# A change to a kernel

A Trainium2 kernel in raw Bass. Each change is traced through the code before it is run; then its result is given, and at the end why.

## The inputs

The reference program's inputs, by name, type and shape:

~~~text
x: float32 [32, 64, 128]
ctx_1024: float32 [32, 64, 128]
L0_xattn_Wq: float32 [128, 128]
L0_xattn_bq: float32 [128]
L0_xattn_Wk: float32 [128, 128]
L0_xattn_bk: float32 [128]
L0_xattn_Wv: float32 [128, 128]
L0_xattn_bv: float32 [128]
L0_xattn_Wo: float32 [128, 128]
L0_xattn_bo: float32 [128]
L0_ffn_w_gate: float32 [128, 8]
L0_ffn_w_g: float32 [8, 128, 176]
L0_ffn_w_u: float32 [8, 128, 176]
L0_ffn_w_d: float32 [8, 176, 128]
L1_xattn_Wq: float32 [128, 128]
L1_xattn_bq: float32 [128]
L1_xattn_Wk: float32 [128, 128]
L1_xattn_bk: float32 [128]
L1_xattn_Wv: float32 [128, 128]
L1_xattn_bv: float32 [128]
L1_xattn_Wo: float32 [128, 128]
L1_xattn_bo: float32 [128]
L1_ffn_gate_w: float32 [128, 8]
L1_ffn_W1: float32 [8, 128, 512]
L1_ffn_b1: float32 [8, 512]
L1_ffn_W2: float32 [8, 512, 128]
L1_ffn_b2: float32 [8, 128]
~~~

## The kernel

This version passes the check below. Parts that the changes do not touch are left out, as marked.

~~~python
import itertools
from contextlib import ExitStack
import numpy as np
import concourse.bass as bass
from concourse import mybir
F32 = mybir.dt.float32
F16 = mybir.dt.float16
BF16 = mybir.dt.bfloat16
U32 = mybir.dt.uint32
ALU = mybir.AluOpType
ACT = mybir.ActivationFunctionType
AX = mybir.AxisListType
P = 128
SEQ = 64
PER_TILE = P // SEQ
D = 128
HEADS = 16
HD = D // HEADS
PAIRS = HEADS // 2
QUADS = 4
QUAD = HEADS // QUADS
HALF = HEADS * SEQ // 2
VW = HD + 1
EXPERTS = 8
# ... lines 25 to 28 left out
STEPS1 = M1 // P
# ... lines 30 to 32 left out
G = 4
EPS = 1e-5
WSCALE = 1024.0
# ... lines 36 to 48 stand in the diff
        eng.wait_ge(sem, value)
def build(nc, a, out):
    tokens = a["x"].shape[0] * a["x"].shape[1]
    TILES = tokens // P
    GROUPS = TILES // G
    GT = G * P
    with ExitStack() as ctx:
        def sb(name, shape, dt):
            return ctx.enter_context(nc.sbuf_tensor(name, shape, dt))
        def sems(names, suffix=""):
            return {n: ctx.enter_context(nc.semaphore(n + suffix)) for n in names.split()}
        x = sb("x_res", [P, TILES, D], F32)
        mv = sb("mean_var", [P, TILES, 2], F32)
        rstd = sb("rstd", [P, TILES], F32)
# ... lines 63 to 69 stand in the diff
        ident = sb("ident", [P, P], F32)
        ident16 = sb("ident16", [P, P], F16)
        iota8 = sb("iota8", [P, EXPERTS], F32)
        expert_rows = sb("expert_rows", [P, HID0], F16)
        two_rows = sb("two_rows", [P, P], F16)
# ... lines 75 to 91 left out
        b2_rows = sb("b2_rows", [P, EXPERTS, D], F16)
        before16 = sb("before16", [P, P], F16)
# ... lines 94 to 106 stand in the diff
        keys = sb("keys", [P, 2, QUAD, tokens], F16)
        q_T = sb("q_T", [P, 2, tokens], F16)
# ... lines 109 to 113 left out
        rows32 = w0_words[:, 0:TILES * ROW].rearrange("p (t r) -> p t r", r=ROW)
        slots32 = w0_words[:, TILES * ROW:(TILES + 2 * LOADS) * ROW].rearrange("p (m h r) -> p m h r", m=LOADS, r=ROW)
        w12_flat = sb("w12", [P, 2 * 2 * EXPERTS * M1], F16)
        w12 = w12_flat[:, :].rearrange("p (i c n) -> p i c n", i=2, c=8)
        w1 = w12[:, :, 0:4, :].rearrange("p i c (e f) -> p i (c e) f", f=M1)
# ... lines 119 to 130 stand in the diff
        def carve(shape, dt):
            n = int(np.prod(shape)) * (4 if dt == F32 else 2) // 4
            ap = area[:, used[0]:used[0] + n]
            used[0] += n
            assert used[0] <= 13136, used
            if dt != F32:
                ap = ap.bitcast(dt)
            names = "abcd"[:len(shape)]
            if len(shape) > 1:
                ap = ap.rearrange(f"p ({' '.join(names)}) -> p {' '.join(names)}", **dict(zip(names[1:], shape[1:])))
            return ap
# ... lines 142 to 156 left out
        act_f = carve([4, GT], F32)
# ... lines 158 to 173 left out
        comb16 = carve([TILES, P], F16)
        comb_end = used[0]
        used[0] = comb_words
        pick = carve([TILES, 2, EXPERTS], F32)
        chosen16 = carve([TILES, EXPERTS], F16)
        ranked = carve([4, EXPERTS], F32)
        picked = carve([4, 2, EXPERTS], F32)
# ... lines 181 to 191 stand in the diff
        xT_now = fx[:, 0, 0:2 * P].rearrange("p (n k) -> p n k", n=2)
        xs_T = fx[:, 1, :].bitcast(F16).rearrange("p (m i k) -> p m i k", m=2, i=2)
        hid1 = area[:, 2048:6144].bitcast(F16).rearrange("p (n i k) -> p n i k", n=8, i=2)
        ys = [part[:, n, :, :] for part in (area[:, 6144:7168].rearrange("p (n h d) -> p n h d", n=4, h=2),
                                            fx[:, 2:4, :].rearrange("p g (m h d) -> p (g m) h d", m=2, h=2)) for n in range(4)]
        ps = ctx.enter_context(nc.psum_tensor("ps", [P, 8, 512], F32))
        half_bank = [ps[:, b, :].bitcast(F16) for b in range(8)]
        m_bank = ps[:, 7, 2 * P:2 * P + P // 2].bitcast(BF16)
        PARTS = ((0, 4), (4, 8), (8, 12), (12, 15), (15, 16))
        part_bank = (0, 1, 2, 3, 5)
        POOL_ROWS = 12
        s = sems("ld_x0 ld_x1 ld_x2 ld_x3 ld_c0 ld_c1 ld_c2 ld_c3 ld_w0 ld_w1 ld_k ld_s col_ps cols ids ones wt_ps wt_hi wt_lo ct_ps ct_hi ct_lo "
                 "small_hi small_lo zero st agg ag rs out_d ch0_in ch_in0 ch_in1 ch_hi ch_lo init bv bo_ps bo b2")
# ... lines 205 to 211 stand in the diff
        SUM = [F[1][f"sum{n}"] for n in range(GROUPS)]
        sorted_rows = nc.dram_tensor("sorted_rows", (EXPERTS * SLOTS + ST, ROW), U32).ap()
        expert_sums = nc.dram_tensor("expert_sums", (2 * SLOTS + MT * ST, D), F32).ap()
# ... lines 215 to 222 left out
        PIECES = len(PIECE_STEPS)
        x_dram = a["x"].rearrange("b s d -> (b s) d").rearrange("(t p) d -> p t d", p=P)
# ... lines 225 to 230 stand in the diff
            return next((p for p, (t0, t1) in enumerate(SORT_PARTS) if t == t1 + 2), None)
        def part_ranked(t):
# ... lines 233 to 235 left out
        def value_parts(j, h2):
            rows = slice(64 * h2, 64 * h2 + 64)
            f = ps[rows, 4 + j % 2, :].rearrange("p (s a h v) -> p s a h v", s=4, h=2, v=HD)[:, :, :, h2, :]
            hi, lo = (vals[rows, c, 2 * j:2 * j + 2, :, :, h2, 0:HD].rearrange("p t b a v -> p (t b) a v") for c in range(2))
# ... lines 240 to 242 left out
        def _(sp):
# ... lines 244 to 253 left out
            def place_keys(l, part):
# ... lines 255 to 259 left out
                for n in range(QUADS):
                    for j in range(QUAD):
                        rows = slice(32 * n + HD * j, 32 * n + HD * j + HD)
# ... lines 263 to 279 left out
            def load_chunk(c):
                sp.dma_start(w_stage[:, c % 2, :].rearrange("p (a b) -> p a b", b=chunks[c].shape[2]),
# ... lines 282 to 285 left out
            sp.wait_ge(s["init"], 16 * 5)
            for n in range(FILLS):
# ... lines 288 to 294 stand in the diff
            for c in range(2, len(chunks)):
                sp.wait_ge(s["ch_lo"], PIECES + 2 * (c - 1))
                load_chunk(c)
            place_keys(1, 0)
            place_keys(1, 1)
# ... lines 300 to 317 stand in the diff
            for g in range(GROUPS):
                for h in range(2):
                    t0 = G * g + 2 * h
                    sp.wait_ge(q["add"], (G + 2) * g + G + h + 1)
                    sp.dma_start(out_dram[:, t0:t0 + 2, :], x[:, t0:t0 + 2, :]).then_inc(s["out_d"], 16)
            sp.wait_ge(s["out_d"], 16 * 2 * GROUPS)
        @block.scalar
        def _(act):
# ... lines 326 to 334 left out
            def keys_high(l, g):
                n = GROUPS * l + g
                act.wait_ge(KV["k_ps"], n + 1)
                nc.scalar.activation(k_T[:, 0, g * GT:(g + 1) * GT], ps[:, 2 + g % 2, :], ACT.Identity,
                                     bias=bias16[:, 3 * l + 1:3 * l + 2]).then_inc(KV["k_hi"], 1)
            def values_high(l, j):
                act.wait_ge(KV["v_ps"], 2 * GROUPS * l + j + 1)
                for h2 in range(2):
                    hi, lo, f = value_parts(j, h2)
# ... lines 344 to 349 left out
            def queries_high(l, g):
                n = GROUPS * l + g
                act.wait_ge(KV["q_ps"], n + 1)
                nc.scalar.activation(q_T[:, 0, g * GT:(g + 1) * GT], ps[:, 7, :], ACT.Identity,
                                     bias=bias16[:, 3 * l:3 * l + 1]).then_inc(KV["q_hi"], 1)
# ... lines 355 to 358 left out
            def attention(l):
                q = A
                def step(t):
# ... lines 362 to 412 left out
            def routing_high(q, p):
                t0, t1 = PARTS[p]
# ... lines 415 to 435 left out
            def experts0():
                q = F[0]
                for n in range(N0 + 1):
# ... lines 439 to 442 left out
                    if n >= 1:
                        act.wait_ge(q["gt"], n)
                        positive_wait(act, q["down"], n - 4)
                        nc.scalar.activation(hid[:, (n - 1) % 4, 0, :], gated[:, (n - 1) % 4, :], ACT.Copy).then_inc(q["hi"], 1)
                    if n % K0 in CHUNK_STEPS:
                        c = 4 * (n // K0) + CHUNK_STEPS.index(n % K0)
                        act.wait_ge((s["ch_in0"], s["ch_in1"])[c % 2], 16 * (c // 2 + 1))
                        nc.scalar.activation(w12[:, 0, c, :], w_stage[:, c % 2, :], ACT.Copy, scale=WSCALE).then_inc(s["ch_hi"], 1)
            def experts1():
                q = F[1]
# ... lines 453 to 485 stand in the diff
                act.wait_ge(q["pr"], 4)
                for g in range(GROUPS):
                    act.wait_ge(SUM[g], 32)
                    for t in range(G * g, G * g + G):
                        nc.scalar.activation(sums[:, 1, t, :], sums[:, 1, t, :], ACT.Copy, scale=prob[:, t, 1:2]).then_inc(q["wq"], 1)
# ... lines 491 to 530 left out
        def _(pool):
# ... lines 532 to 553 left out
            def attention(l):
                q = A
                def step(t):
# ... lines 557 to 568 left out
                    if alive(t + 3):
# ... lines 570 to 576 left out
                        nc.gpsimd.tensor_tensor(m_lo, m4, m_hi, ALU.subtract).then_inc(q["ml"], 1)
                    if alive(t + 1):
                        pool.wait_ge(q["p_f"], T + 2)
                        pool.wait_ge(q["p_hi"], 2 * T + 4)
# ... lines 581 to 587 stand in the diff
                    step(t)
            def scatter(t):
                q = F[1]
                if t == 0:
                    pool.wait_ge(q["tok"], 1)
                pool.wait_ge(q["place"], next(p for p, (t0, t1) in enumerate(SORT_PARTS) if t0 <= t < t1) + 1)
# ... lines 594 to 600 stand in the diff
                nc.gpsimd.tensor_scalar(b2_hi[32:33, :, :], b2_raw[32:33, :, :], WSCALE, None, ALU.mult).then_inc(s["b2"], 1)
                pool.wait_ge(s["b2"], 33)
                nc.gpsimd.tensor_scalar(b2_raw[32:33, :, :], b2_raw[32:33, :, :], WSCALE, None, ALU.mult).then_inc(s["b2"], 1)
                pool.wait_ge(s["b2"], 34)
                nc.gpsimd.tensor_tensor(b2_rows[32:33, :, :], b2_raw[32:33, :, :], b2_hi[32:33, :, :], ALU.subtract).then_inc(s["b2"], 1)
# ... lines 606 to 626 left out
                row_normalise(1, t)
            pool.wait_ge(s["init"], 16 * (5 + FILLS + 1))
# ... lines 629 to 640 stand in the diff
        def _(dve):
            def spread(t, slot):
# ... lines 643 to 713 left out
            def attention(l):
# ... lines 715 to 733 left out
                def step(t):
# ... lines 735 to 777 left out
                    if alive(t + 3):
# ... lines 779 to 781 left out
                        for h in range(2):
                            nc.vector.tensor_reduce(mx[:, v, h * hh:(h + 1) * hh], ps[:, 2 * v + h, :].rearrange("p (h k) -> p h k", k=SEQ),
                                                    axis=AX.X, op=ALU.max).then_inc(q["mx"], 1)
                    if alive(t - 1):
                        dve.wait_ge(q["y_ps"], T)
                        nc.vector.scalar_tensor_tensor(x[:, t - 1, :], ps[:, 7, P:2 * P], inv, x[:, t - 1, :], ALU.mult, ALU.add).then_inc(q["res"], 1)
# ... lines 788 to 800 left out
            rank_steps = itertools.count(1)
            def sort_step(t):
                i = part_chosen(t)
                if i is not None:
                    choose(i)
# ... lines 806 to 811 stand in the diff
                r, n = slice(t0, t1), t1 - t0
                c = 320 + EXPERTS * (t0 % 4)
                dve.wait_ge(q["lg_ps"], t1)
                nc.vector.tensor_copy(logits[:, r, :], ps[:, 7, c:c + n * EXPERTS].rearrange("p (t e) -> p t e", e=EXPERTS)).then_inc(q["lg"], 1)
                dve.wait_ge(q["lg"], i + 1)
                for t in range(t0, t1):
# ... lines 818 to 822 left out
                nc.vector.tensor_copy(rows32[:, r, D:D + 2], top_i[:, r, 0:2]).then_inc(q["rk"], 1)
# ... lines 824 to 827 left out
                nc.vector.tensor_tensor(chosen16[:, r, :], pick[:, r, 0, :], pick[:, r, 1, :], ALU.add).then_inc(q["a16"], 1)
            def locate(i):
                q = F[1]
                t0, t1 = SORT_PARTS[i]
# ... lines 832 to 836 left out
                nc.vector.tensor_tensor(bases[:, (i + 1) % 2, :], ps[:, 7, 384:392], base, ALU.add).then_inc(q["bs"], 1)
                dve.wait_ge(q["rk"], next(rank_steps))
                nc.vector.tensor_tensor(picked[:, 0:n, :, :], pick[:, r, :, :], ranked[:, 0:n, :].unsqueeze(2).broadcast_to([P, n, 2, EXPERTS]),
                                        ALU.mult).then_inc(q["rk"], 1)
                dve.wait_ge(q["rk"], next(rank_steps))
                with nc.allow_low_precision(reason="row numbers, whole and below 2 ** 15"):
                    nc.vector.tensor_reduce(place[:, r, :], picked[:, 0:n, :, :], axis=AX.X, op=ALU.add).then_inc(q["place"], 1)
                dve.wait_ge(q["place"], i + 1)
                dve.wait_ge(q["bs"], i + 1)
            def sort_rows():
# ... lines 847 to 890 stand in the diff
                nc.vector.scalar_tensor_tensor(w_out[c][:, 1, r], w_stage0[c][:, r], WSCALE, w_out[c][:, 0, r],
                                               ALU.mult, ALU.subtract).then_inc(s["ch_lo"], 1)
# ... lines 893 to 921 left out
                nc.vector.tensor_tensor(comb, one_hot[:, 0, :, :], one_hot[:, 1, :, :], ALU.add).then_inc(q["cb"], 1)
                dve.wait_ge(q["cb"], 1)
                for col in (HI_ROW, HI2_ROW):
                    nc.vector.tensor_copy(comb16[:, :, col:col + EXPERTS], comb).then_inc(q["c16"], 1)
# ... lines 926 to 929 left out
                nc.vector.tensor_copy(combT[:, 0:tokens // 2], half_bank[6]).then_inc(q["ct_d"], 1)
# ... lines 931 to 934 left out
            def rank(q, p):
                t0, t1 = PARTS[p]
# ... lines 937 to 945 left out
            def low(q, p):
                t0, t1 = PARTS[p]
# ... lines 948 to 959 left out
                    nc.vector.tensor_tensor(gated[:, n % 4, :], ps[:, 4 + n % 2, :], act_f[:, n % 4, :], ALU.mult).then_inc(q["gt"], 1)
# ... lines 961 to 982 left out
                for t in range(G):
                    mean_var(t)
# ... lines 985 to 1012 stand in the diff
                    for t in range(G * g, G * g + G):
                        nc.vector.scalar_tensor_tensor(x[:, t, :], sums[:, 0, t, :], prob[:, t, 0:1], x[:, t, :], ALU.mult, ALU.add).then_inc(q["add"], 1)
                    for h in range(2):
                        t0 = G * g + 2 * h
                        dve.wait_ge(q["add"], (G + 2) * g + G + h)
                        dve.wait_ge(q["wq"], t0 + 2)
                        nc.vector.tensor_tensor(x[:, t0:t0 + 2, :], x[:, t0:t0 + 2, :], sums[:, 1, t0:t0 + 2, :], ALU.add).then_inc(q["add"], 1)
# ... lines 1020 to 1060 left out
        def _(pe):
            def three(dst, lhs, rhs, start=True, stop=True, **kw):
                pe.matmul(dst, lhs[0], rhs[0], start=start, stop=False, **kw)
                pe.matmul(dst, lhs[0], rhs[1], start=False, stop=False, **kw)
                return pe.matmul(dst, lhs[1], rhs[0], start=False, stop=stop, **kw)
# ... lines 1066 to 1277 left out
            def routing(l):
# ... lines 1279 to 1288 left out
                for t in range(TILES):
                    c = (t % 8) * P
                    mm = pe.transpose(half_bank[6 + t // 8][:, c:c + P], comb16[:, t, :], ident16[:, :])
                    if t % 8 == 7:
                        mm.then_inc(q["ct_ps"], 1)
            def down(dst, h, w, first, last):
                for t in range(G):
                    r = slice(t * P, (t + 1) * P)
                    mm = three(dst[:, r], (h[:, 0, r], h[:, 1, r]), w, start=first and t == 0, stop=last, skip_group_check=True)
# ... lines 1298 to 1309 left out
            def experts0():
                q = F[0]
                pe.wait_ge(q["ct_d"], 1)
                for n in range(N0 + LAG0):
# ... lines 1314 to 1323 left out
                    if n >= LAG0:
                        j = n - LAG0
                        pe.wait_ge(q["lo"], j + 1)
                        g, f = divmod(j, STEPS0)
                        if f == 0 and g >= 2:
                            pe.wait_ge(q["res"], g)
                        down(ps[:, 6 + g % 2, :], hid[:, j % 4, :, :],
                             (wd[:, 0, f * P:(f + 1) * P], wd[:, 1, f * P:(f + 1) * P]), f == 0, f == STEPS0 - 1).then_inc(q["down"], 1)
# ... lines 1332 to 1385 stand in the diff
            transpose_weights(0)
            pe.wait_ge(s["ld_k"], 16 * 6)
# ... lines 1388 to 1418 left out
def constants():
    rows = np.zeros((P, HID0), np.float16)
    for r in (HI_ROW, LO_ROW):
        rows[r + np.arange(HID0) // M0, np.arange(HID0)] = 1
    two = np.zeros((P, P), np.float16)
    two[[0, 32]] = 1
# ... lines 1425 to 1437 stand in the diff
    earlier = (lane < np.arange(P)[None, :]).astype(np.float16)
    p, c = np.arange(P)[:, None], np.arange(HALF)[None, :]
    minus = -((p % 32 < 2 * QUAD) & (p // 32 % 2 == c // (HALF // 2)) & (p % QUAD == c // SEQ % QUAD)).astype(np.float16)
    return {"minus_ones": minus, "table": table, "filler": fill.reshape(P, 4 * ROW), "before16": earlier, "ident": np.eye(P, dtype=np.float32), "expert_rows": rows, "two_rows": two,
            "iota8": np.broadcast_to(np.arange(EXPERTS, dtype=np.float32), (P, EXPERTS)).copy()}
# ... lines 1443 to 1455 left out
~~~

## The check

Each version is built for the chip and then run in the instruction-level simulator with its race detector on. The run must end, and the outputs must be finite and agree with the reference within bounds. A version can fail by a data race, a semaphore race, a deadlock, NaN or inf, wrong values, a read of memory that it has not written, or a refusal by the build. The simulator fills memory that was never written with NaN and refuses most reads of bytes that still belong to an earlier tile. The race detector takes semaphore waits and drains, with what follows from them, as order. Queue order serves between TensorE's matmuls and transposes, except in the row-tile case below; on another engine it does not order a compute instruction's write after an earlier compute instruction's read, whatever the distance. It also counts as data races, when nothing orders them, two engines on one PSUM bank and 32-partition quadrant, reads included; two matmuls from different row tiles of one tiling mode into one bank and quadrant; and two Pool instructions in which different Q7 cores both read or both write the same 16 partitions, the cores being counted from each operand's start partition. A wait on an engine's compute instruction covers its earlier compute instructions. Most reads of SBUF or PSUM bytes last written under another tensor's name are refused, padding included.

## Change 1, to the kernel above

~~~diff
--- before.py
+++ after.py
@@ -36,13 +36,20 @@
 ASCALE = 16.0
 ROW = D + 4
 SLOTS = 2048
-ST = 256
-MT = 23
+ST = 128
+PAIR = 2 * ST
+EARLY = 10
+MT0 = 12
+MT1 = 28
+MT = MT0 + MT1
+NP0 = MT0 // 2
+NP = MT // 2
+LAST = NP - 1
 LOADS = 4
 OUTS = 8
 FILLS = 16
-SORT_PARTS = ((0, 4), (4, 8), (8, 10), (10, 12), (12, 14), (14, 15), (15, 16))
-TABLE = 192
+SORT_PARTS = ((0, 4), (4, 8), (8, EARLY), (EARLY, 12), (12, 14), (14, 15), (15, 16))
+TABLE = 202
 HI_ROW, LO_ROW, HI2_ROW = 0, 32, 64
 def positive_wait(eng, sem, value):
     if not isinstance(value, int) or value > 0:
@@ -63,7 +70,6 @@
         mv_now = sb("mv_now", [P, 2 * G, 2], F32)
         act_warm = sb("act_warm", [P, 2], F32)
         zero_eps = sb("zero_eps", [P, 2], F32)
-        b1_now = sb("b1_now", [P, STEPS1, MT], F32)
         minus_half = sb("minus_half", [P, 1], F32)
         stats = sb("stats", [P, 2 * G, 6], F32)
         wait_carrier = sb("wait_carrier", [P, 2], F32)
@@ -94,13 +100,13 @@
         every16 = sb("every16", [P, P], F16)
         table = sb("table", [P, TABLE], F32)
         token_id = table[:, 0:16]
-        multiples = table[:, 16:24]
-        lane = table[:, 24:25]
-        tile_id = table[:, 25:25 + MT]
-        spare_row = table[:, 48:48 + 2 * MT].rearrange("p (j h) -> p j h", h=2)
-        tile_first = table[:, 168:168 + MT]
-        upto = table[:, 96:160].rearrange("p (a b) -> p a b", b=EXPERTS)
-        first_row = table[:, 160:168]
+        multiples = table[:, 16:32]
+        lane = table[:, 32:33]
+        tile_id = table[:, 33:33 + MT1]
+        tile_first = table[:, 61:61 + MT1]
+        spare_row = table[:, 89:89 + MT].rearrange("p (j h) -> p j h", h=2)
+        upto = table[:, 129:193].rearrange("p (a b) -> p a b", b=EXPERTS)
+        first_row = table[:, 193:201]
         filler_rows = sb("filler_rows", [P, 4 * ROW], F32)
         shift = sb("shift", [P, TILES], F32)
         ctx_T = sb("ctx_T", [P, 2, tokens], F16)
@@ -119,12 +125,13 @@
         w2 = w12[:, :, 4:8, :].rearrange("p i c (e j d) -> p i (c e) j d", j=STEPS1, d=D)
         w_stage = sb("w_stage", [P, 2, 2 * M1], F32)
         b1_rows = w_stage[0:EXPERTS, 0, 0:M1]
+        b1_now = w_stage[:, 1, 0:STEPS1 * MT].rearrange("p (f j) -> p f j", f=STEPS1)
         b2_raw = q_T[0:33, :, :].rearrange("p i n -> p (i n)").bitcast(F32)[:, 0:EXPERTS * D].rearrange("p (e d) -> p e d", e=EXPERTS)
         b2_hi = q_T[0:33, 1, 0:EXPERTS * D].rearrange("p (e d) -> p e d", e=EXPERTS)
         sums = keys[:, :, :, :].rearrange("p i j k -> p (i j k)").bitcast(F32)[:, 0:2 * TILES * D].rearrange("p (c t d) -> p c t d", c=2, d=D)
         filler = filler_rows[:, :].bitcast(U32).unsqueeze(1).broadcast_to([P, 2, 4 * ROW])
-        passed = expert_rows[:, 0:2 * MT * EXPERTS].bitcast(F32).rearrange("p (t e) -> p t e", e=EXPERTS)
-        weighed = expert_rows[:, 2 * MT * EXPERTS:4 * MT * EXPERTS].bitcast(F32).rearrange("p (t e) -> p t e", e=EXPERTS)
+        passed = expert_rows[:, 0:2 * MT1 * EXPERTS].bitcast(F32).rearrange("p (t e) -> p t e", e=EXPERTS)
+        weighed = expert_rows[:, 2 * MT1 * EXPERTS:4 * MT1 * EXPERTS].bitcast(F32).rearrange("p (t e) -> p t e", e=EXPERTS)
         w_stage0 = [w12_flat[:, :].bitcast(F32)[:, n * HID0:(n + 1) * HID0] for n in range(3)]
         area = sb("area", [P, 13136], F32)
         used = [0]
@@ -181,11 +188,15 @@
         place = carve([TILES, 2], F32).bitcast(U32)
         bases = carve([2, EXPERTS], F32)
         counts, tiles_of, ends = (carve([EXPERTS], F32) for n in range(3))
-        spans = carve([EXPERTS, 8], F32)
+        spans = carve([EXPERTS, 16], F32)
+        spans8 = carve([EXPERTS, EXPERTS], F32)
+        done = carve([EXPERTS + 1], F32)
+        done_step, left, begin = (carve([EXPERTS], F32) for n in range(3))
+        first_done = carve([1], F32)
         tile_e, tile_n, tile_row = (carve([MT], F32) for n in range(3))
         expert_i, row_i = (carve([MT], F32).bitcast(U32) for n in range(2))
         own_e = carve([MT], F32)
-        to_row = carve([MT, 2], F32).bitcast(U32)
+        to_row = carve([NP, 2], F32).bitcast(U32)
         own, to_now = (carve([2, 2], F32) for n in range(2))
         assert used[0] <= comb_end
         used[0] = comb_end
@@ -205,7 +216,7 @@
         KV = sems("k_ps k_hi k_lo v_ps v_hi v_lo kd0 kd1 xh xt_ps xt q_ps q_hi q_lo", "_kv")
         A = sems("s_half s_ps mx mh ml mt_ps mt fold ex p_ps p_hi p_f p_lo p_lop o_ps rd on ot_ps ot y_ps res", "_a")
         F = [sems("xh xt_ps xt_hi lg_ps lg top idx ex pr up act hi lo down "
-                  + ("xd xt_lo oh cb c16 ct_ps ct_a ct_d res t1 gt", "a16 rk_ps rk bs place tbl b1_ps b1 slots_ps xs_hi xs_lo gate y "
+                  + ("xd xt_lo oh cb c16 ct_ps ct_a ct_d res t1 gt", "sa a16 rk_ps rk bs place tbl b1_ps b1 slots_ps xs_hi xs_lo gate y "
                      "tok nm wq sc ld0 ld1 ld2 ld3 so0 so1 so2 so3 so4 so5 so6 so7 sum0 sum1 sum2 sum3 add")[l], f"_f{l}") for l in range(2)]
         LD = [F[1][f"ld{n}"] for n in range(LOADS)]
         SO = [F[1][f"so{n}"] for n in range(OUTS)]
@@ -225,6 +236,14 @@
         c_dram = a["ctx_1024"].rearrange("b s d -> (b s) d").rearrange("(t p) d -> p t d", p=P)
         out_dram = out.rearrange("b s d -> (b s) d").rearrange("(t p) d -> p t d", p=P)
         W_NAMES = [f"L{l}_xattn_W{n}" for l in range(2) for n in "qkvo"]
+        def halves(j):
+            return range(1) if j == LAST else range(2)
+        def width(j):
+            return ST * len(halves(j))
+        def rows_loaded(j):
+            return 16 * sum(len(halves(i)) for i in range(j % LOADS, j + 1, LOADS))
+        def rows_stored(n, before=NP):
+            return 16 * sum(len(halves(i)) for i in range(n, before, OUTS))
         def alive(t):
             return not isinstance(t, int) or 0 <= t < TILES
         def part_chosen(t):
@@ -288,7 +307,7 @@
                 r = slice(EXPERTS * SLOTS // FILLS * n, EXPERTS * SLOTS // FILLS * (n + 1))
                 sp.dma_start(sorted_rows[r, :].rearrange("(p m r) w -> p m (r w)", p=P, m=2), filler).then_inc(s["init"], 16)
             sp.dma_start(sorted_rows[EXPERTS * SLOTS:EXPERTS * SLOTS + ST, :].rearrange("(p r) w -> p (r w)", p=P),
-                         filler_rows[:, 0:2 * ROW].bitcast(U32)).then_inc(s["init"], 16)
+                         filler_rows[:, 0:ROW].bitcast(U32)).then_inc(s["init"], 16)
             sp.wait_ge(A["s_ps"], TILES)
             for r in (0, 32):
                 sp.dma_start(b2_raw[r:r + 1, :, :], a["L1_ffn_b2"].rearrange("(o e) d -> o e d", o=1)).then_inc(s["b2"], 16)
@@ -300,18 +319,23 @@
             sp.wait_ge(s["ch_lo"], PIECES + 2 * len(chunks))
             sp.dma_start(b1_rows, a["L1_ffn_b1"]).then_inc(s["b2"], 16)
             q = F[1]
+            def first_row_of(j, h):
+                return sp.value_load(row_i[0:1, 2 * j + h:2 * j + h + 1], min_val=0, max_val=EXPERTS * SLOTS)
             sp.wait_ge(q["tbl"], 2)
-            rows = [sp.value_load(row_i[0:1, j:j + 1], min_val=0, max_val=EXPERTS * SLOTS) for j in range(LOADS)]
-            sp.wait_ge(q["sc"], 2 * 16 * TILES)
-            for j in range(MT):
+            rows = [[first_row_of(j, h) for h in halves(j)] for j in range(LOADS)]
+            sp.wait_ge(q["sa"], 2 * 16 * EARLY)
+            for j in range(NP):
+                if j == NP0:
+                    sp.wait_ge(q["tbl"], 5)
+                    sp.wait_ge(q["sc"], 2 * 16 * (TILES - EARLY))
                 if j >= LOADS:
                     sp.wait_ge(q["slots_ps"], j - LOADS + 1)
                     sp.wait_ge(q["gate"], j - LOADS + 1)
-                    rows.append(sp.value_load(row_i[0:1, j:j + 1], min_val=0, max_val=EXPERTS * SLOTS))
-                row = rows[j]
-                sp.dma_start(slots32[:, j % LOADS, :, :].bitcast(U32), sorted_rows[bass.ds(row, ST), :].rearrange("(p h) w -> p h w", h=2)).then_inc(LD[j % LOADS], 16)
+                    rows.append([first_row_of(j, h) for h in halves(j)])
+                for h in halves(j):
+                    sp.dma_start(slots32[:, j % LOADS, h, :].bitcast(U32), sorted_rows[bass.ds(rows[j][h], ST), :]).then_inc(LD[j % LOADS], 16)
             for n in range(OUTS):
-                sp.wait_ge(SO[n], 32 * len(range(n, MT, OUTS)))
+                sp.wait_ge(SO[n], rows_stored(n))
             for g in range(GROUPS):
                 sp.dma_start(sums[:, 0, G * g:G * (g + 1), :],
                              expert_sums[0:SLOTS, :].rearrange("(p t) d -> p t d", p=P)[:, G * g:G * (g + 1), :]).then_inc(SUM[g], 16)
@@ -453,33 +477,45 @@
                 def slots_high(j):
                     act.wait_ge(q["slots_ps"], j + 1)
                     positive_wait(act, q["up"], 2 * j - 2)
-                    nc.scalar.activation(xs_T[:, j % 2, 0, :], ps[:, 4 + j % 2, 0:ST], ACT.Copy).then_inc(q["xs_hi"], 1)
+                    nc.scalar.activation(xs_T[:, j % 2, 0, 0:width(j)], ps[:, 4 + j % 2, 0:width(j)], ACT.Copy).then_inc(q["xs_hi"], 1)
                 def weigh(j):
                     act.wait_ge(q["down"], j + 1)
-                    positive_wait(act, SO[j % OUTS], 32 * (j // OUTS))
-                    nc.scalar.activation(ys[j % OUTS], ps[:, 6 + j % 2, 0:ST].rearrange("p (h d) -> p h d", h=2), ACT.Copy,
+                    positive_wait(act, SO[j % OUTS], rows_stored(j % OUTS, j))
+                    n = len(halves(j))
+                    nc.scalar.activation(ys[j % OUTS][:, 0:n, :], ps[:, 6 + j % 2, 0:width(j)].rearrange("p (h d) -> p h d", h=n), ACT.Copy,
                                          scale=1 / WSCALE).then_inc(q["y"], 1)
-                act.wait_ge(q["b1_ps"], 1)
-                nc.scalar.activation(b1_now[:, :, :], ps[:, 3, 0:STEPS1 * MT].rearrange("p (f j) -> p f j", f=STEPS1), ACT.Copy).then_inc(q["b1"], 1)
+                def first_biases(part):
+                    t0, t1 = ((0, MT0), (MT0, MT))[part]
+                    act.wait_ge(q["b1_ps"], part + 1)
+                    nc.scalar.activation(b1_now[:, :, t0:t1], ps[:, 4 + part, PAIR:PAIR + STEPS1 * (t1 - t0)].rearrange("p (f j) -> p f j", f=STEPS1),
+                                         ACT.Copy).then_inc(q["b1"], 1)
+                first_biases(0)
                 slots_high(0)
                 slots_high(1)
                 act.wait_ge(q["b1"], 1)
-                for j in range(MT):
+                for j in range(NP):
+                    if j == NP0:
+                        act.wait_ge(q["b1"], 2)
                     for u in range(2):
                         n = 2 * j + u
                         act.wait_ge(q["up"], n + 1)
                         positive_wait(act, q["lo"], n - 3)
                         for f in range(2):
-                            nc.scalar.activation(act_f[:, n % 4, f * ST:(f + 1) * ST], ps[:, n % 4, f * ST:(f + 1) * ST], ACT.Gelu,
-                                                 bias=b1_now[:, 2 * u + f, j:j + 1], scale=1 / WSCALE).then_inc(q["act"], 1)
-                    if j + 2 < MT:
+                            for h in halves(j):
+                                r = slice(f * PAIR + h * ST, f * PAIR + h * ST + ST)
+                                mm = nc.scalar.activation(act_f[:, n % 4, r], ps[:, n % 4, r], ACT.Gelu,
+                                                          bias=b1_now[:, 2 * u + f, 2 * j + h:2 * j + h + 1], scale=1 / WSCALE)
+                        mm.then_inc(q["act"], 1)
+                    if j + 2 < NP:
                         slots_high(j + 2)
+                    if j == NP0 - 2:
+                        first_biases(1)
                     if j >= 2:
                         weigh(j - 2)
-                weigh(MT - 2)
-                weigh(MT - 1)
+                weigh(NP - 2)
+                weigh(NP - 1)
                 for n in range(OUTS):
-                    act.wait_ge(SO[n], 32 * len(range(n, MT, OUTS)))
+                    act.wait_ge(SO[n], rows_stored(n))
                 for g in range(GROUPS):
                     act.dma_start(sums[:, 1, G * g:G * (g + 1), :],
                                   expert_sums[SLOTS:2 * SLOTS, :].rearrange("(p t) d -> p t d", p=P)[:, G * g:G * (g + 1), :]).then_inc(SUM[g], 16)
@@ -581,7 +617,7 @@
                         positive_wait(pool, q["o_ps"], T)
                         nc.gpsimd.tensor_tensor(pT[:, (t + 1) % 2, 1, 4:8, :].rearrange("p a b -> p (a b)"), p_f[:, (t + 1) % 2, :],
                                                 pT[:, (t + 1) % 2, 0, 4:8, :].rearrange("p a b -> p (a b)"), ALU.subtract).then_inc(q["p_lop"], 1)
-                    if l == 1 and TILES // 2 <= t < TILES:
+                    if l == 1 and TILES // 2 <= t <= TILES:
                         scatter(t - TILES // 2)
                 pool.wait_ge(KV["q_ps"], GROUPS * (l + 1))
                 for t in range(-3, TILES + 2):
@@ -594,7 +630,7 @@
                 pool.wait_ge(q["xh"], t + 1)
                 for c in range(2):
                     nc.gpsimd.indirect_dma_start(out=sorted_rows, out_offset=bass.IndirectOffsetOnAxis(ap=place[:, t, c:c + 1], axis=0),
-                                                 in_=rows32[:, t, :].bitcast(U32), in_offset=None).then_inc(q["sc"], 16)
+                                                 in_=rows32[:, t, :].bitcast(U32), in_offset=None).then_inc(q["sa"] if t < EARLY else q["sc"], 16)
             def output_bias_rows():
                 pool.wait_ge(s["b2"], 32)
                 nc.gpsimd.tensor_scalar(b2_rows[0:1, :, :], b2_raw[0:1, :, :], WSCALE, None, ALU.mult)
@@ -629,12 +665,12 @@
             nc.gpsimd.tensor_copy(rows32[:, :, D + 2], token_id).then_inc(F[1]["tok"], 1)
             attention(1)
             q = F[1]
-            for t in range(TILES // 2, TILES):
+            for t in range(TILES // 2 + 1, TILES):
                 scatter(t)
-            for j in range(MT):
+            for j in range(NP):
                 pool.wait_ge(q["gate"], j + 1)
                 pool.wait_ge(q["y"], j + 1)
-                for h in range(2):
+                for h in halves(j):
                     nc.gpsimd.indirect_dma_start(out=expert_sums, out_offset=bass.IndirectOffsetOnAxis(ap=to_row[:, j, h:h + 1], axis=0),
                                                  in_=ys[j % OUTS][:, h, :], in_offset=None).then_inc(SO[j % OUTS], 16)
         @block.vector
@@ -806,6 +842,12 @@
                 i = part_ranked(t)
                 if i is not None:
                     locate(i)
+                if t == EARLY + 3:
+                    early_counts()
+                if t == EARLY + 4:
+                    early_tiles()
+                if t == EARLY + 5:
+                    early_rows()
             def choose(i):
                 q = F[1]
                 t0, t1 = SORT_PARTS[i]
@@ -847,44 +889,87 @@
                 q = F[1]
                 for t in range(TILES + 1, TILES + 4):
                     sort_step(t)
-                tile_table(q)
                 dve.wait_ge(q["top"], TILES)
                 nc.vector.tensor_tensor(diff, top_v[:, :, 1], top_v[:, :, 0], ALU.subtract).then_inc(q["pr"], 1)
+            def shares():
+                q = F[1]
                 dve.wait_ge(q["ex"], 1)
                 nc.vector.tensor_scalar(diff, prob[:, :, 1], 1.0, None, ALU.add).then_inc(q["pr"], 1)
                 dve.wait_ge(q["pr"], 2)
                 nc.vector.reciprocal(prob[:, :, 0], diff).then_inc(q["pr"], 1)
                 dve.wait_ge(q["pr"], 3)
                 nc.vector.tensor_tensor(prob[:, :, 1], prob[:, :, 1], prob[:, :, 0], ALU.mult).then_inc(q["pr"], 1)
-            def tile_table(q):
-                over_e = lambda ap: ap.unsqueeze(1).broadcast_to([P, MT, EXPERTS])
-                over_t = lambda ap: ap.unsqueeze(2).broadcast_to([P, MT, EXPERTS])
+            over_e = lambda ap, n: ap.unsqueeze(1).broadcast_to([P, n, EXPERTS])
+            over_t = lambda ap, n: ap.unsqueeze(2).broadcast_to([P, n, EXPERTS])
+            def whole_tiles(into):
+                q = F[1]
+                nc.vector.tensor_tensor(spans, counts.unsqueeze(2).broadcast_to([P, EXPERTS, 16]),
+                                        multiples.unsqueeze(1).broadcast_to([P, EXPERTS, 16]), ALU.is_gt).then_inc(q["rk"], 1)
+                dve.wait_ge(q["rk"], next(rank_steps))
+                nc.vector.tensor_reduce(into, spans, axis=AX.X, op=ALU.add).then_inc(q["rk"], 1)
+                dve.wait_ge(q["rk"], next(rank_steps))
+            def last_tiles(number):
+                q = F[1]
+                nc.vector.tensor_tensor(spans8, upto, number.unsqueeze(1).broadcast_to([P, EXPERTS, EXPERTS]), ALU.mult).then_inc(q["rk"], 1)
+                dve.wait_ge(q["rk"], next(rank_steps))
+                nc.vector.tensor_reduce(ends, spans8, axis=AX.X, op=ALU.add).then_inc(q["rk"], 1)
+                dve.wait_ge(q["rk"], next(rank_steps))
+            def tile_experts(t0, n):
+                q = F[1]
+                nc.vector.tensor_tensor(passed[:, 0:n, :], over_t(tile_id[:, 0:n], n), over_e(ends, n), ALU.is_ge).then_inc(q["rk"], 1)
+                dve.wait_ge(q["rk"], next(rank_steps))
+                nc.vector.tensor_reduce(tile_e[:, t0:t0 + n], passed[:, 0:n, :], axis=AX.X, op=ALU.add).then_inc(q["rk"], 1)
+                dve.wait_ge(q["rk"], next(rank_steps))
+                nc.vector.tensor_scalar(expert_i[:, t0:t0 + n], tile_e[:, t0:t0 + n], EXPERTS - 1.0, None, ALU.min).then_inc(q["tbl"], 1)
+            def tile_rows(t0, n, step):
+                q = F[1]
+                nc.vector.tensor_tensor(weighed[:, 0:n, :], passed[:, 0:n, :], over_e(step, n), ALU.mult).then_inc(q["rk"], 1)
+                dve.wait_ge(q["rk"], next(rank_steps))
+                nc.vector.tensor_reduce(tile_n[:, 0:n], weighed[:, 0:n, :], axis=AX.X, op=ALU.add).then_inc(q["rk"], 1)
+                dve.wait_ge(q["rk"], next(rank_steps))
+                nc.vector.scalar_tensor_tensor(tile_n[:, 0:n], tile_n[:, 0:n], -float(ST), tile_first[:, 0:n], ALU.mult, ALU.add).then_inc(q["rk"], 1)
+                dve.wait_ge(q["rk"], next(rank_steps))
+                nc.vector.scalar_tensor_tensor(tile_row[:, 0:n], tile_e[:, t0:t0 + n], float(SLOTS), tile_n[:, 0:n], ALU.mult, ALU.add).then_inc(q["rk"], 1)
+                dve.wait_ge(q["rk"], next(rank_steps))
+                nc.vector.tensor_scalar(row_i[:, t0:t0 + n], tile_row[:, 0:n], first_done if t0 else 0.0, float(EXPERTS * SLOTS),
+                                        ALU.add, ALU.min).then_inc(q["tbl"], 1)
+                nc.vector.tensor_scalar(own_e[:, t0:t0 + n], tile_e[:, t0:t0 + n], EXPERTS - 1.0, lane, ALU.min, ALU.is_equal).then_inc(q["tbl"], 1)
+            def early_counts():
+                q = F[1]
+                nc.vector.scalar_tensor_tensor(counts, bases[:, 1, :], 1.0 - ST, first_row, ALU.add, ALU.subtract).then_inc(q["rk"], 1)
+                dve.wait_ge(q["rk"], next(rank_steps))
+                nc.vector.memset(done[:, EXPERTS:EXPERTS + 1], 0.0).then_inc(q["rk"], 1)
+                dve.wait_ge(q["rk"], next(rank_steps))
+                whole_tiles(tiles_of)
+            def early_tiles():
+                q = F[1]
+                last_tiles(tiles_of)
+                nc.vector.tensor_tensor(begin, ends, tiles_of, ALU.subtract).then_inc(q["rk"], 1)
+                dve.wait_ge(q["rk"], next(rank_steps))
+                tile_experts(0, MT0)
+            def early_rows():
+                q = F[1]
+                nc.vector.tensor_scalar(begin, begin, float(MT0), None, ALU.min).then_inc(q["rk"], 1)
+                dve.wait_ge(q["rk"], next(rank_steps))
+                nc.vector.scalar_tensor_tensor(done[:, 0:EXPERTS], ends, float(MT0), begin, ALU.min, ALU.subtract).then_inc(q["rk"], 1)
+                dve.wait_ge(q["rk"], next(rank_steps))
+                nc.vector.tensor_tensor(done_step, done[:, 1:EXPERTS + 1], done[:, 0:EXPERTS], ALU.subtract).then_inc(q["rk"], 1)
+                dve.wait_ge(q["rk"], next(rank_steps))
+                nc.vector.tensor_scalar(first_done, done[:, 0:1], float(ST), None, ALU.mult).then_inc(q["rk"], 1)
+                dve.wait_ge(q["rk"], next(rank_steps))
+                tile_rows(0, MT0, tiles_of)
+            def late_table():
+                q = F[1]
                 nc.vector.tensor_tensor(counts, bases[:, len(SORT_PARTS) % 2, :], first_row, ALU.subtract).then_inc(q["rk"], 1)
                 dve.wait_ge(q["rk"], next(rank_steps))
-                nc.vector.tensor_tensor(spans, counts.unsqueeze(2).broadcast_to([P, EXPERTS, 8]),
-                                        multiples.unsqueeze(1).broadcast_to([P, EXPERTS, 8]), ALU.is_gt).then_inc(q["rk"], 1)
-                dve.wait_ge(q["rk"], next(rank_steps))
-                nc.vector.tensor_reduce(tiles_of, spans, axis=AX.X, op=ALU.add).then_inc(q["rk"], 1)
-                dve.wait_ge(q["rk"], next(rank_steps))
-                nc.vector.tensor_tensor(spans, upto, tiles_of.unsqueeze(1).broadcast_to([P, EXPERTS, EXPERTS]), ALU.mult).then_inc(q["rk"], 1)
-                dve.wait_ge(q["rk"], next(rank_steps))
-                nc.vector.tensor_reduce(ends, spans, axis=AX.X, op=ALU.add).then_inc(q["rk"], 1)
-                dve.wait_ge(q["rk"], next(rank_steps))
-                nc.vector.tensor_tensor(passed, over_t(tile_id), over_e(ends), ALU.is_ge).then_inc(q["rk"], 1)
-                dve.wait_ge(q["rk"], next(rank_steps))
-                nc.vector.tensor_reduce(tile_e, passed, axis=AX.X, op=ALU.add).then_inc(q["rk"], 1)
-                dve.wait_ge(q["rk"], next(rank_steps))
-                nc.vector.tensor_scalar(expert_i, tile_e, EXPERTS - 1.0, None, ALU.min).then_inc(q["tbl"], 1)
-                nc.vector.tensor_tensor(weighed, passed, over_e(tiles_of), ALU.mult).then_inc(q["rk"], 1)
-                dve.wait_ge(q["rk"], next(rank_steps))
-                nc.vector.tensor_reduce(tile_n, weighed, axis=AX.X, op=ALU.add).then_inc(q["rk"], 1)
-                dve.wait_ge(q["rk"], next(rank_steps))
-                nc.vector.scalar_tensor_tensor(tile_n, tile_n, -float(ST), tile_first, ALU.mult, ALU.add).then_inc(q["rk"], 1)
-                dve.wait_ge(q["rk"], next(rank_steps))
-                nc.vector.scalar_tensor_tensor(tile_row, tile_e, float(SLOTS), tile_n, ALU.mult, ALU.add).then_inc(q["rk"], 1)
-                dve.wait_ge(q["rk"], next(rank_steps))
-                nc.vector.tensor_scalar(row_i, tile_row, float(EXPERTS * SLOTS), None, ALU.min).then_inc(q["tbl"], 1)
-                nc.vector.tensor_scalar(own_e, tile_e, EXPERTS - 1.0, lane, ALU.min, ALU.is_equal).then_inc(q["tbl"], 1)
+                whole_tiles(tiles_of)
+                nc.vector.tensor_tensor(left, tiles_of, done[:, 0:EXPERTS], ALU.subtract).then_inc(q["rk"], 1)
+                dve.wait_ge(q["rk"], next(rank_steps))
+                nc.vector.tensor_tensor(begin, left, done_step, ALU.subtract).then_inc(q["rk"], 1)
+                dve.wait_ge(q["rk"], next(rank_steps))
+                last_tiles(left)
+                tile_experts(MT0, MT1)
+                tile_rows(MT0, MT1, begin)
             def chunk0_low(n):
                 c, r = n // 2, slice(n % 2 * HID0 // 2, (n % 2 + 1) * HID0 // 2)
                 dve.wait_ge(s["ch_hi"], n + 1)
@@ -985,28 +1070,35 @@
             def experts1():
                 q = F[1]
                 def arrive(j):
-                    m = j % LOADS
+                    m, n = j % LOADS, len(halves(j))
                     dve.wait_ge(q["xs_hi"], j + 1)
-                    nc.vector.tensor_tensor(xs_T[:, j % 2, 1, :], ps[:, 4 + j % 2, 0:ST], xs_T[:, j % 2, 0, :], ALU.subtract).then_inc(q["xs_lo"], 1)
-                    dve.wait_ge(LD[m], 16 * (j // LOADS + 1))
-                    nc.vector.tensor_scalar(own[:, j % 2, :], slots32[:, m, :, D], tile_e[:, j:j + 1], -float(SLOTS), ALU.is_equal, ALU.mult).then_inc(q["rk"], 1)
+                    nc.vector.tensor_tensor(xs_T[:, j % 2, 1, 0:width(j)], ps[:, 4 + j % 2, 0:width(j)], xs_T[:, j % 2, 0, 0:width(j)],
+                                            ALU.subtract).then_inc(q["xs_lo"], 1)
+                    dve.wait_ge(LD[m], rows_loaded(j))
+                    nc.vector.tensor_tensor(own[:, j % 2, 0:n], slots32[:, m, 0:n, D], tile_e[:, 2 * j:2 * j + n], ALU.is_equal).then_inc(q["rk"], 1)
                     dve.wait_ge(q["rk"], next(rank_steps))
-                    nc.vector.tensor_tensor(to_now[:, j % 2, :], own[:, j % 2, :], slots32[:, m, :, D + 2], ALU.add).then_inc(q["rk"], 1)
+                    nc.vector.scalar_tensor_tensor(to_now[:, j % 2, 0:n], own[:, j % 2, 0:n], -float(SLOTS), slots32[:, m, 0:n, D + 2],
+                                                   ALU.mult, ALU.add).then_inc(q["rk"], 1)
                     dve.wait_ge(q["rk"], next(rank_steps))
-                    nc.vector.tensor_tensor(to_row[:, j, :], to_now[:, j % 2, :], spare_row[:, j, :], ALU.min).then_inc(q["gate"], 1)
-                dve.wait_ge(q["tbl"], 3)
+                    nc.vector.tensor_tensor(to_row[:, j, 0:n], to_now[:, j % 2, 0:n], spare_row[:, j, 0:n], ALU.min).then_inc(q["gate"], 1)
                 arrive(0)
                 arrive(1)
-                for j in range(MT):
+                for j in range(NP):
                     for u in range(2):
                         n = 2 * j + u
-                        dve.wait_ge(q["act"], 2 * n + 2)
+                        dve.wait_ge(q["act"], n + 1)
                         positive_wait(dve, q["down"], (n - 8) // 2 + 1 if n >= 8 else 0)
-                        nc.vector.tensor_copy(hid1[:, n % 8, 0, :], act_f[:, n % 4, :]).then_inc(q["hi"], 1)
+                        w = width(j)
+                        a_now, h_hi, h_lo = (ap.rearrange("p (f k) -> p f k", f=2)[:, :, 0:w]
+                                             for ap in (act_f[:, n % 4, :], hid1[:, n % 8, 0, :], hid1[:, n % 8, 1, :]))
+                        nc.vector.tensor_copy(h_hi, a_now).then_inc(q["hi"], 1)
                         dve.wait_ge(q["hi"], n + 1)
-                        nc.vector.tensor_tensor(hid1[:, n % 8, 1, :], act_f[:, n % 4, :], hid1[:, n % 8, 0, :], ALU.subtract).then_inc(q["lo"], 1)
-                    if j + 2 < MT:
+                        nc.vector.tensor_tensor(h_lo, a_now, h_hi, ALU.subtract).then_inc(q["lo"], 1)
+                    if j + 2 < NP:
                         arrive(j + 2)
+                    if j == 0:
+                        late_table()
+                        shares()
                 dve.wait_ge(q["pr"], 4)
                 for g in range(GROUPS):
                     dve.wait_ge(SUM[g], 32)
@@ -1332,54 +1424,64 @@
             def experts1():
                 q = F[1]
                 def turn(j):
-                    pe.wait_ge(LD[j % LOADS], 16 * (j // LOADS + 1))
+                    pe.wait_ge(LD[j % LOADS], rows_loaded(j))
                     positive_wait(pe, q["xs_lo"], j - 1)
-                    for h in range(2):
+                    for h in halves(j):
                         mm = pe.transpose(ps[:, 4 + j % 2, h * P:(h + 1) * P], slots32[:, j % LOADS, h, 0:D], ident[:, :])
                     mm.then_inc(q["slots_ps"], 1)
                 def up(j, e):
                     pe.wait_ge(q["xs_lo"], j + 1)
                     for u in range(2):
                         n = 2 * j + u
-                        positive_wait(pe, q["act"], 2 * (n - 3))
-                        for f2 in range(2):
-                            f = 2 * u + f2
-                            fs = slice(f * P, (f + 1) * P)
-                            mm = three(ps[:, n % 4, f2 * ST:(f2 + 1) * ST], (w1[:, 0, e, fs], w1[:, 1, e, fs]),
-                                       (xs_T[:, j % 2, 0, :], xs_T[:, j % 2, 1, :]))
+                        positive_wait(pe, q["act"], n - 3)
+                        for h in halves(j):
+                            for f2 in range(2):
+                                f = 2 * u + f2
+                                fs = slice(f * P, (f + 1) * P)
+                                r = slice(h * ST, h * ST + ST)
+                                mm = three(ps[:, n % 4, f2 * PAIR + h * ST:f2 * PAIR + h * ST + ST], (w1[:, 0, e[h], fs], w1[:, 1, e[h], fs]),
+                                           (xs_T[:, j % 2, 0, r], xs_T[:, j % 2, 1, r]))
                         mm.then_inc(q["up"], 1)
                 def down(j, e):
                     positive_wait(pe, q["y"], j - 1)
                     dst = [ps[:, 6 + j % 2, h * P:(h + 1) * P] for h in range(2)]
-                    for h in range(2):
-                        pe.matmul(dst[h], two_rows[:, :], b2_rows[:, e, :], start=(h == 0), stop=False, skip_group_check=True)
+                    for h in halves(j):
+                        pe.matmul(dst[h], two_rows[:, :], b2_rows[:, e[h], :], start=(h == 0), stop=False, skip_group_check=True)
                     for f in range(STEPS1):
                         n = 2 * j + f // 2
                         if f % 2 == 0:
                             pe.wait_ge(q["lo"], n + 1)
-                        w = (w2[:, 0, e, f, :], w2[:, 1, e, f, :])
-                        for h in range(2):
+                        for h in halves(j):
+                            w = (w2[:, 0, e[h], f, :], w2[:, 1, e[h], f, :])
                             r = slice((2 * (f % 2) + h) * P, (2 * (f % 2) + h + 1) * P)
                             mm = three(dst[h], (hid1[:, n % 8, 0, r], hid1[:, n % 8, 1, r]), w,
                                        start=False, stop=(f == STEPS1 - 1), skip_group_check=True)
                     mm.then_inc(q["down"], 1)
-                pe.wait_ge(q["tbl"], 1)
+                def first_biases(part):
+                    t0, t1 = ((0, MT0), (MT0, MT))[part]
+                    pe.wait_ge(q["tbl"], 3 * part + 3)
+                    for f in range(STEPS1):
+                        c = PAIR + f * (t1 - t0)
+                        mm = pe.matmul(ps[:, 4 + part, c:c + t1 - t0], b1_rows[:, f * P:(f + 1) * P], own_e[0:EXPERTS, t0:t1], start=True, stop=True)
+                    mm.then_inc(q["b1_ps"], 1)
+                def load_experts(j):
+                    if j == NP0:
+                        pe.wait_ge(q["tbl"], 4)
+                    return [pe.value_load(expert_i[0:1, 2 * j + h:2 * j + h + 1], min_val=0, max_val=EXPERTS - 1) for h in halves(j)]
                 pe.wait_ge(s["ch_lo"], PIECES + 2 * len(chunks))
                 pe.wait_ge(s["b2"], 51)
-                experts = [pe.value_load(expert_i[0:1, 0:1], min_val=0, max_val=EXPERTS - 1)]
-                pe.wait_ge(q["tbl"], 3)
-                for f in range(STEPS1):
-                    mm = pe.matmul(ps[:, 3, f * MT:(f + 1) * MT], b1_rows[:, f * P:(f + 1) * P], own_e[0:EXPERTS, :], start=True, stop=True)
-                mm.then_inc(q["b1_ps"], 1)
+                first_biases(0)
+                experts = [load_experts(0)]
                 turn(0)
                 turn(1)
-                pe.wait_ge(q["b1"], 1)
-                for j in range(MT + 2):
-                    if j < MT:
-                        if j + 1 < MT:
-                            experts.append(pe.value_load(expert_i[0:1, j + 1:j + 2], min_val=0, max_val=EXPERTS - 1))
+                for j in range(NP + 2):
+                    if j < NP:
+                        if j + 1 < NP:
+                            experts.append(load_experts(j + 1))
+                        if j == NP0 - 2:
+                            first_biases(1)
                         up(j, experts[j])
-                        if j + 2 < MT:
+                        if j + 2 < NP:
                             turn(j + 2)
                     if j >= 2:
                         down(j - 2, experts[j - 2])
@@ -1425,13 +1527,13 @@
     table = np.zeros((P, TABLE), np.float32)
     lane = np.arange(P)[:, None]
     table[:, 0:16] = SLOTS + 16 * lane + np.arange(16)
-    table[:, 16:24] = ST * np.arange(8)
-    table[:, 24] = lane[:, 0]
-    table[:, 25:25 + MT] = np.arange(MT)
-    table[:, 48:48 + 2 * MT] = 2 * SLOTS + P * np.arange(2 * MT) + lane
-    table[:, 96:160] = (np.arange(8)[None, :] <= np.arange(8)[:, None]).reshape(-1)
-    table[:, 160:168] = SLOTS * np.arange(8)
-    table[:, 168:168 + MT] = ST * np.arange(MT)
+    table[:, 16:32] = ST * np.arange(16)
+    table[:, 32] = lane[:, 0]
+    table[:, 33:33 + MT1] = np.arange(MT1)
+    table[:, 61:61 + MT1] = ST * np.arange(MT1)
+    table[:, 89:89 + MT] = 2 * SLOTS + P * np.arange(MT) + lane
+    table[:, 129:193] = (np.arange(8)[None, :] <= np.arange(8)[:, None]).reshape(-1)
+    table[:, 193:201] = SLOTS * np.arange(8)
     fill = np.zeros((P, 4, ROW), np.float32)
     fill[:, :, D:D + 2] = 255
     fill[:, :, D + 2] = 2 ** 20
~~~

### Trace

1. Hunks in order.
- Constants: ST 256→128, PAIR=256, EARLY=10, MT0=12, MT1=28, MT=40, NP0=6, NP=20, LAST=19, TABLE=202.
- Buffers: the `b1_now` tensor goes, and its name becomes a view of `w_stage[:, 1, ...]`; table columns move; `passed` and `weighed` take MT1 rows.
- Carves: `spans` of 16, `spans8`, `done`, `done_step`, `left`, `begin`, `first_done`, and `to_row` with NP rows. Semaphore `sa` is added.
- Helpers `halves`, `width`, `rows_loaded`, `rows_stored`.
- SP: filler tail of ST rows; loads per half; wait `sa`, then at j=6 `tbl` 5 and `sc`.
- ACT: `first_biases(0)` and `(1)` from PSUM banks 4 and 5; `act` counted once per u.
- Pool: scatter range up to t=TILES; `sa` for t<10; stores per half.
- DVE: the tile table is split into three early calls and `late_table`; `shares` moves; `arrive` and the hid1 split are by width.
- PE: two experts per pair; the bias matmul moves from bank 3 to banks 4 and 5; `pe.wait_ge(q["b1"], 1)` goes.
- Constants table is refilled.

2. Table columns: 0-16, 16-32, 32, 33-61, 61-89, 89-129, 129-193, 193-201, inside 202. The views and the numpy fill agree. `spare_row` has 40 columns, seen as 20 by 2, matching `to_row` of [NP, 2].

3. Carve space. From `comb_words`: 256+64+32+64 = 416; place 32, bases 16, three of 8, giving 488; spans 128, spans8 64, done 9, three of 8, one, giving 714; tile arrays 120, integers 80, `own_e` 40, `to_row` 40, last pair 8, giving 1002 words. `comb16` alone is 1024 words and ends at `comb_end`, with `comb_words` no later than its start, so the assertion holds.

4. Are 12 early tiles always full? Ten token tiles give 2560 entries. Remainders take at most 8*127 = 1016, leaving over 12 full tiles, so at least 13. `counts` with `1.0 - ST` compared by `is_gt` to 128k gives the floor: 127 gives 0, 128 gives 1. All tiles number at most 39; pairs 0..19 with one half at j=19 cover tiles 0..38. The counts suffice.

5. Late row numbers. For expert e, `begin = left - done_step` summed over the passed experts gives the sum of `left` minus (done[e] - done[0]). Times -128, plus `first_done` = 128*done[0], the row is e*2048 + 128*(t - sum + done[e]). For tile_e = 8, `done[8]` = 0 gives a row of at least 16384, which the min clips. The formula is right.

6. Which base does `early_counts` read? `locate(i)` writes `bases[:, (i + 1) % 2, :]`, so i=2 writes slot 1. The printed test uses t1+2 for one list; the other helper's lines are left out. If ranking is at t1+3, part (8,10) is located at t=13, just before `if t == EARLY + 3`. Slot 1 is next written by i=4, after the `rk` waits that cover the read.

7. `rk` and `tbl`. Each new `rk` increment is followed by one `next(rank_steps)` wait. `tbl` runs 1,2,3 early and 4,5,6 late. SP waits 2 and 5 after `row_i`; PE waits 3 and 6 for `own_e`, and 4 for `expert_i` at load 6. These agree with the order of increments. The overwrites of `tile_row` and `tile_n` in the late call come after later `rk` waits, which cover the early reads.

8. Early loads against late scatters: does SP read rows that a scatter still writes? Early rows are below each expert's floored count, filled by tokens of t<10, and `sp.wait_ge(q["sa"], 2 * 16 * EARLY)` is 320 = 20 DMAs of 16. Late scatters go to higher rows. The passing code already has many scatters into `sorted_rows` with no printed wait between them, at different rows, so disjoint rows give no overlap here either.

9. `b1_now` in `w_stage` slot 1: 4*40 = 160 of 1024 columns (STEPS1 is 4 by the loops). ACT writes it after `b1_ps`, which PE raises after `s["ch_lo"]` at its full count, so the last chunk has been read. `b1_rows` is in slot 0. Same tensor name, disjoint bytes.

10. PSUM in `experts1`, first trip. PE runs `first_biases(0)`: four matmuls into `ps[:, 4, 256:304]`, the last raising `b1_ps` to 1. Then `load_experts(0)`, then `turn(0)`. ACT, on `act.wait_ge(q["b1_ps"], part + 1)`, reads `ps[:, 4 + part, PAIR:...]`, that is bank 4, all 128 partitions. `turn(0)` transposes into `ps[:, 4 + j % 2, h * P:(h + 1) * P]`, bank 4, columns 0-255, all partitions.

11. Does anything hold `turn(0)` behind the ACT read? Its waits are `LD[0]` ≥ `rows_loaded(0)` = 32 and `positive_wait(pe, q["xs_lo"], -1)`, which emits nothing. `LD[0]` comes from SP, which waited on `tbl` 2 and `sa`; loads 0..3 have no gate. Neither depends on `b1`. The value load in between waits on no ACT semaphore. `pe.wait_ge(q["b1"], 1)`, which formerly stood before the loop, is gone, and even in that place it came after both turns; it worked because the biases lay in bank 3, which the turns do not touch.

12. Do disjoint columns save it? The Trainium skill's PSUM page states that a TensorE write and a ScalarE read of one bank and quadrant collide even at disjoint columns, and that hardware does not arbitrate. The check counts this as a data race. The first `b1_now` activation and the first transpose are therefore unordered in bank 4 on every schedule.

13. Could the later chain order them anyway? `up(0)` waits `xs_lo` 1, which follows ACT's `xs_hi` 1 and so the bias read; but `turn(0)` has been issued before `up(0)`. The order is one step late.

14. Second part. At PE j=4, `first_biases(1)` writes bank 5 after only the `tbl` 6 wait. `turn(5)`, issued at j=3, filled bank 5, and its readers are `slots_high(5)` on ACT and `arrive(5)` on DVE. PE's latest `xs_lo` wait before the bias matmuls is 4 (from `up(3)` and `turn(5)`), while those readers need 6. DVE's `tbl` 6 comes at j=0, before `arrive(5)` at j=3. These are unordered too. Then ACT's `first_biases(1)` reads bank 5, and `turn(7)` at j=5 waits on `xs_lo` 6, not on `b1` 2: a third pair.

15. Other places. `act` is one per u: `positive_wait(pe, q["act"], n - 3)` for bank n%4 releases n-4's read; DVE waits n+1. Consistent. `rows_stored(j % OUTS, j)` counts the earlier halves only. At j=19 one half runs everywhere: turn, up, down, store. Pool scatters 0..8 inside attention and 9..15 after it, without gap. No circular wait appears: `late_table` depends only on DVE's own earlier work and on `arrive(2)`. Instruction forms look legal, and bank columns end at 304 and 368.

16. Weighing: the table arithmetic, counts, space and views hold, and no build refusal shows. The bank 4 overlap between ACT's bias read and `turn(0)` is met first, on every schedule, with the two bank 5 overlaps after it. The forecast is a data race by PSUM bank conflict.

Verdict before the run: it fails with a data race (chance of passing: 6 in 100).

### Result

The version failed with a data race.

~~~text
PsumBankConflict: PSUM bank conflict (core 0): Activation READ(ps) and the earlier PE WRITE(ps) both use PSUM bank 4, partitions 0-31, and nothing orders them: the earlier instruction is PE instruction #3464 and engine Activation is only synchronized with PE instructions through #3462.
Prior Instruction I-9618 :  PE Matmult out=[dt.float32@ps_set+2176:[[4096, 128], [1, 128]]] in=[dt.float32@ident_set:[[128, 128], [1, 128]], dt.float32@w0_set+2244:[[4224, 128], [1, 128]]] start_tensor_calc=True stop_tensor_calc=True is_transpose=True tile_size=(128, 128) tile_position=(0, 0)  update:S[slots_ps_f1]++1
Current Instruction I-1917 : ACT Activation wait:S[b1_ps_f1]>=1 out=[dt.float32@w_stage_set+1024:[[2048, 128], [40, 4], [1, 12]]] in=[dt.float32@ps_set+2304:[[4096, 128], [1, 48]], 0, 1, 0] func=ActivationFunctionType.Copy  update:S[b1_f1]++1
~~~

## Trying a fix

Steps 10 to 12 found this fault: `turn(0)` writes bank 4 as PE #3464, while the Activation behind `b1_ps_f1` ≥ 1 is ordered only through #3462. PE must wait for `b1` 1 before that turn. Step 14's bank 5 pairs need `xs_lo` 6 and `b1` 2.

~~~diff
--- before.py
+++ after.py
@@ -1473,4 +1473,5 @@
                 first_biases(0)
                 experts = [load_experts(0)]
+                pe.wait_ge(q["b1"], 1)
                 turn(0)
                 turn(1)
@@ -1479,7 +1480,10 @@
                         if j + 1 < NP:
                             experts.append(load_experts(j + 1))
+                        up(j, experts[j])
                         if j == NP0 - 2:
+                            pe.wait_ge(q["xs_lo"], NP0)
                             first_biases(1)
-                        up(j, experts[j])
+                        if j == NP0 - 1:
+                            pe.wait_ge(q["b1"], 2)
                         if j + 2 < NP:
                             turn(j + 2)
~~~

Each bias read now ends before the next transpose in its bank, and `xs_lo` 6 puts both readers of `turn(5)` before the second bias matmuls. No circle arises: `arrive(5)` needs only `up(3)` and `turn(5)`, and ACT raises `b1` 2 after `up(4)` and `turn(6)`, both already issued. The remaining risk is a second fault that the first hid, in the early loads or in `shares()`, whose buffers are carved in left-out lines and now are used beside `hid1`. Chance of passing: 72 in 100.

The patched version passed the check.

The run confirms that the patched version passes the check; it was not run on a chip. The patch cures the fault by adding the missing orders. PE gives up issuing `turn(0)` and `turn(7)` beside ACT's bias copies. "`arrive(5)` needs only `up(3)` and `turn(5)`" is false: ACT's queue has `weigh(0)` before `slots_high(5)`, and it waits for `down` 1, whose `down(0)` is issued earlier. The `shares()` doubt rested on left-out lines. No run tested the bank 5 waits alone.

## Why change 1 failed

The deciding rule stands in the check, and the Trainium skill's page "PSUM — Partial Sum Buffer" agrees: two engines on one bank and quadrant conflict whatever the columns. Before the change the biases lay in bank 3, which no turn writes, and `b1` 1 was waited for before the loop.

A chip is exposed too: that page says that hardware does not arbitrate, that an overlap raises `PSUM_COLLISION`, and that colliding reads mostly return wrong data. Whether these accesses overlap in time on a chip is not run.

The trace in hindsight. The forecast was right, and steps 10 to 12 decided it. The message names the second transpose of `turn(0)`, where step 12 names the first; both come after the last PE instruction that ACT is ordered behind. Step 6 rested on left-out lines, as it says; step 3's "`comb_words` no later than its start" rests on a definition that is not printed.

Step 14's bank 5 overlaps are not in the message, but the printed waits support them. The patched version orders both sides: `xs_lo` 6 before the second bias matmuls, and `b1` 2 before `turn(7)`.

The passing run lets the table, space and semaphore doubts of steps 2 to 9 rest for the check.

To carry over. When a small matmul result moves into spare columns of a PSUM bank that another producer also fills, check both sides in each shared quadrant: the small matmul must be ordered against the other engines' reads of what the bank held before, and the next TensorE write into that bank against the other engine's read of the small result. Disjoint columns give no protection, and a wait that stands after that write comes too late.
